# A change to a kernel

A Trainium2 kernel in raw Bass. Each change is traced through the code before it is run; then its result is given, and at the end why.

## The inputs

From the reference program:

~~~python
kernel_name = 'mk_seq_preln_d1_jaxref_r8_fcc31f'
_drawn_inputs = setup_inputs
def setup_inputs(seed: int=0):
    np.random.seed(seed)
    _w = jnp.asarray
    def _L0_attn_setup():
        import jax, jax.numpy as jnp
        import numpy as np
        B, T, C = (64, 32, 128)
        N_HEAD, HEAD_SIZE, KV_RANK = (16, 64, 128)
        BLOCK_SIZE = 32
        key = jax.random.key(seed)
        ks = jax.random.split(key, 5)
        HD = N_HEAD * HEAD_SIZE
        def init(k, shape):
            fan_in = shape[0]
            bound = 1.0 / np.sqrt(fan_in)
            return jax.random.uniform(k, shape, jnp.float32, -bound, bound)
        return {'x': jax.random.normal(ks[0], (B, T, C), jnp.float32), 'w_kv_down': init(ks[1], (C, KV_RANK)), 'w_kv_up': init(ks[2], (KV_RANK, 2 * HD)), 'w_q': init(ks[3], (C, HD)), 'w_out': init(ks[4], (HD, C))}
    _L0_attn_in = _L0_attn_setup()
    def _L0_ffn_setup():
        import jax, jax.numpy as jnp
        import numpy as np
        D_MODEL = 128
        HIDDEN = 512
        NUM_EXPERTS = 8
        TOP_K = 2
        DEPTH = 12
        DEPTH_SCALE = 1.0 / np.sqrt(DEPTH)
        key = jax.random.key(seed)
        k_x, k_r, k_g, k_u, k_d = jax.random.split(key, 5)
        s_in = 1.0 / np.sqrt(D_MODEL)
        s_hid = 1.0 / np.sqrt(HIDDEN)
        return {'x': jax.random.normal(k_x, (2, 256, D_MODEL), dtype=jnp.float32), 'Wr': jax.random.normal(k_r, (D_MODEL, NUM_EXPERTS), dtype=jnp.float32) * s_in, 'Wg': jax.random.normal(k_g, (NUM_EXPERTS, D_MODEL, HIDDEN), dtype=jnp.float32) * s_in, 'Wu': jax.random.normal(k_u, (NUM_EXPERTS, D_MODEL, HIDDEN), dtype=jnp.float32) * s_in, 'Wd': jax.random.normal(k_d, (NUM_EXPERTS, HIDDEN, D_MODEL), dtype=jnp.float32) * s_hid}
    _L0_ffn_in = _L0_ffn_setup()
    _d = {'L0_attn_x': _L0_attn_in['x'], 'L0_attn_w_kv_down': _L0_attn_in['w_kv_down'], 'L0_attn_w_kv_up': _L0_attn_in['w_kv_up'], 'L0_attn_w_q': _L0_attn_in['w_q'], 'L0_attn_w_out': _L0_attn_in['w_out'], 'L0_ffn_Wr': _L0_ffn_in['Wr'], 'L0_ffn_Wg': _L0_ffn_in['Wg'], 'L0_ffn_Wu': _L0_ffn_in['Wu'], 'L0_ffn_Wd': _L0_ffn_in['Wd']}
    _x0 = _d['L0_attn_x']
    _d['L0_attn_x'] = jax.random.normal(jax.random.fold_in(jax.random.key(seed), 1), (8, 512, 128), dtype=_x0.dtype)
    del _x0
    return _d
def setup_inputs(seed=0):
    import zlib
    import numpy as np
    out = dict(_drawn_inputs(seed))
    spreads = {}
    factors = {'L0_attn_w_q': 6.597}
    for name, (base, spread) in spreads.items():
        noise = np.random.default_rng([zlib.crc32(name.encode()), seed]).standard_normal(out[name].shape)
        drawn = base * np.exp(spread * noise) if base else spread * noise
        out[name] = jnp.asarray(drawn.astype(out[name].dtype))
    for name, factor in factors.items():
        out[name] = (out[name] * factor).astype(out[name].dtype)
    return out
~~~

## The kernel

This version passes the check below. Parts that the changes do not touch are left out, as marked.

~~~python
from contextlib import ExitStack
import numpy as np
import concourse.bass as bass
from concourse import mybir
F32 = mybir.dt.float32
F32R = mybir.dt.float32r
BF16 = mybir.dt.bfloat16
I32 = mybir.dt.int32
U32 = mybir.dt.uint32
ALU = mybir.AluOpType
ACT = mybir.ActivationFunctionType
AX = mybir.AxisListType
P = 128
B, T, C = 8, 512, 128
NT = T // P
NH, HD = 16, 64
NP = NH // 2
R = 128
NTOK = B * T
TILES = NTOK // P
RING = 4
E, HID, K = 8, 512, 2
HC = HID // P
STEPS = B * NP
REGION = NTOK
XB = 4
FILLS = NP
ORDER = [1, 0, 2, 3]
POS = {i: k for k, i in enumerate(ORDER)}
ROW = C + 2
# ... lines 31 to 43 stand in the diff
MASKED = -1e30
BIG = 3e38
RANK_COL, TOTAL_COL = 64, 128
FAR = 2 * NTOK
def seen(eng, sem, count):
    if not isinstance(count, int) or count > 0:
        eng.wait_ge(sem, count)
def first_slot(t):
    return 2 * t if t < WIDE else t + WIDE
def tile_of(j):
    return j // 2 if j < BROAD else j - WIDE
def slots_of(t):
    return range(first_slot(t), first_slot(t + 1))
def landings(j):
    return 16 * (j // RING + 1) if j >= 0 else 0
def layer(nc, x, w_down, w_up, w_q, w_out, Wr, Wg, Wu, Wd, out):
    ctx = ExitStack()
    with ctx:
        def sb(name, shape, dt=F32):
            return ctx.enter_context(nc.sbuf_tensor(name, shape, dt))
        def sem(name):
            return ctx.enter_context(nc.semaphore(name))
        rows_dram = nc.dram_tensor("routed_rows", [E * REGION + P, ROW], F32).ap()
        X = sb("X", [P, TILES, C])
# ... lines 68 to 70 left out
        W_ffn = sb("W_ffn", [P, E, 2 * HID])
# ... lines 72 to 119 left out
        tiles_of = sb("tiles_of", [1, 3, 4 + E])
        ends = sb("ends", [1, 2, 4 + E])
        done = sb("done", [1, 2, 1 + E])
        jump = sb("jump", [1, E])
        table_f = sb("table_f", [1, 3, SLOTS])
        table = sb("table", [1, 3, SLOTS], I32)
        landed = sb("landed", [1, RING * (SLOTS // RING + 2)])
        pad_row = sb("pad_row", [P, RING])
# ... lines 128 to 133 left out
        up_hi = Wb[:, :, :]
        up_lo = XT[:, :, :].rearrange("p a n -> p (a n)").rearrange("p (e n) -> p e n", e=E)
        X_flat = X[:, :, :].rearrange("p a n -> p (a n)")
# ... lines 137 to 142 stand in the diff
        silu_sb = [prob[:, q * T:(q + 1) * T] for q in range(2)]
        h_sb = [prob[:, (2 + q) * T:(3 + q) * T] for q in range(2)]
        hT_sb = [PT[:, a, 0, :, :].rearrange("p i q -> p (i q)") for a in range(2)]
        eo_sb = [o[:, q * C:(q + 1) * C] for o in (prob[:, 4 * T:5 * T], y_sb) for q in range(RING)]
        w_up_sb = W_ffn[:, 0:2, :].rearrange("p a n -> p (a n)")
        w_q_sb = W_ffn[:, 2, :]
        w_down_sb = W_ffn[:, 4, 0:R]
        Wq, Wk, Wv = ([Wb[:, a, :] for a in blocks] for blocks in ((2, 3), (6, 7), (0, 4)))
        low_ps = ctx.enter_context(nc.psum_tensor("low_ps", [P, 2 * T], F32))
        mid_ps = ctx.enter_context(nc.psum_tensor("mid_ps", [P, 2 * T], F32))
        top_ps = ctx.enter_context(nc.psum_tensor("top_ps", [P, 2 * T], F32))
        out_ps = ctx.enter_context(nc.psum_tensor("out_ps", [P, T], F32))
        post_ps = ctx.enter_context(nc.psum_tensor("post_ps", [P, T], F32))
# ... lines 156 to 159 left out
        def post_bank(b):
            return post_ps[:, :] if b < B - 1 else y_ps
        ROUTING = 21
# ... lines 163 to 169 stand in the diff
            return ps[:, h * T + o:h * T + o + P * (i + 1)]
        def p_pair(i):
            o = P * i * (i + 1)
# ... lines 173 to 185 left out
        def xT_ps(b):
            return post_ps[:, :] if b else low_ps[:, 0:T]
# ... lines 188 to 191 left out
        S = {n: sem(n) for n in (
            "stats_a", "aggr_a", "rstd_a", "xn_done", "xT_ready", "xThi_done", "xTlo_done",
            "idle_set", "wdT_ready", "wdT_copied", "kv_ready", "whi_done", "wlo_done",
            "qk_ready", "qkhi_done", "qklo_done", "v_ready", "v_copied", "s_ready", "max_done", "exp_done", "inv_done", "norm_done",
            "t0_ready", "t1_ready", "t2_ready", "t3_ready", "t0_copied", "t1_copied", "t2_copied", "t3_copied",
            "y_ready", "y_copied", "out_ready",
# ... lines 198 to 204 stand in the diff
        def _(sp):
            def load_x(b):
                sp.dma_start(X[:, b * NT:(b + 1) * NT, :],
                             x[b * T:(b + 1) * T, :].rearrange("(t p) c -> p t c", p=P)).then_inc(x_in[b], 16)
            def load_up(name, o):
                sp.dma_start(w_up_sb[:, o:o + T], w_up[:, o:o + T]).then_inc(w_in[name], 16)
            def load_q(name, o):
                sp.dma_start(w_q_sb[:, o:o + T], w_q[:, o:o + T]).then_inc(w_in[name], 16)
            sp.dma_start(w_down_sb, w_down).then_inc(w_in["down"], 16)
# ... lines 214 to 221 left out
            sp.dma_start(Wo_sb[:, :, :], w_out.rearrange("(g d) c -> d g c", d=P)).then_inc(wo_in, 16)
            for b in range(2, B):
                load_x(b)
            sp.dma_start(Wr_sb[:, :], Wr).then_inc(S["wr_in"], 16)
            sp.wait_ge(S["wlo_done"], 6)
            for e in range(E):
                sp.dma_start(W_ffn[:, e, 0:HID], Wg[e, :, :]).then_inc(S["ffn_up_in"], 16)
                sp.dma_start(W_ffn[:, e, HID:2 * HID], Wu[e, :, :]).then_inc(S["ffn_up_in"], 16)
            sp.wait_ge(S["rows_written"], 16 * (FILLS + 1))
            for e in range(E):
                sp.dma_start(W_dn[:, e, :, :], Wd[e, :, :].rearrange("(h p) c -> p h c", p=P)).then_inc(S["ffn_down_in"], 16)
            def store_x(b):
                sp.wait_ge(S["x2_done"], b + 1)
                sp.dma_start(out[b * T:(b + 1) * T, :].rearrange("(t p) c -> p t c", p=P),
                             X[:, b * NT:(b + 1) * NT, :]).then_inc(S["x_out"] if b < COUNTED else S["x_late"], 16)
            for b in range(B - 1):
                store_x(b)
            def load_tile(t):
                q, wide = t % RING, t < WIDE
                top = E * REGION - PAIR if wide else E * REGION
                row = nc.sync.value_load(table[0:1, 1, bass.ds(first_slot(t), 1)], min_val=0, max_val=top)
                n = PAIR if wide else P
                src = rows_dram[bass.ds(nc.sync.snap(row), n), :].rearrange("(a p) r -> p a r", p=P)
                seen(sp, S["meta_done"], 2 * (t - RING + 1))
                sp.dma_start(x_in_tile[q][:, 0:n // P, :], src).then_inc(S[f"x_tile_in{q}"], 16)
# ... lines 247 to 261 stand in the diff
                sp.wait_ge(S[f"eo_out{q}"], 16 * len(range(q, SLOTS, RING)))
        @block.gpsimd
        def _(pool):
# ... lines 265 to 268 left out
            nc.gpsimd.memset(base_e[:, :], float(np.e))
            nc.gpsimd.memset(W_dn[:, :, :, :].rearrange("p e h c -> p (e h c)")[:, 0:8 * ROW], 0.0).then_inc(S["zero_tile"], 1)
# ... lines 271 to 284 left out
            nc.gpsimd.iota(const_i[:, 0:SLOTS], pattern=[[1, SLOTS]], base=0, channel_multiplier=0).then_inc(consts, 1)
            pool.wait_ge(consts, 11)
            nc.gpsimd.tensor_copy(slot_id[:, :], const_i[:, 0:SLOTS]).then_inc(consts, 1)
            pool.wait_ge(consts, 12)
            nc.gpsimd.iota(const_i[:, 0:K * NT], pattern=[[0, K], [P, NT]], base=-FAR - T, channel_multiplier=1).then_inc(consts, 1)
            pool.wait_ge(consts, 13)
            nc.gpsimd.tensor_copy(dest[:, :, :].rearrange("p k t -> p (k t)"), const_i[:, 0:K * NT]).then_inc(consts, 1)
            pool.wait_ge(consts, 14)
            nc.gpsimd.iota(const_i[:, 0:RING], pattern=[[P, RING]], base=NTOK, channel_multiplier=1).then_inc(consts, 1)
            pool.wait_ge(consts, 15)
            nc.gpsimd.tensor_copy(pad_row[:, :], const_i[:, 0:RING]).then_inc(consts, 1)
            pool.wait_ge(consts, 16)
            nc.gpsimd.iota(const_i[:, 0:RING * (SLOTS // RING + 2)], pattern=[[16, SLOTS // RING + 2], [0, RING]], base=-16, channel_multiplier=0).then_inc(consts, 1)
            pool.wait_ge(consts, 17)
            nc.gpsimd.tensor_copy(landed[:, :], const_i[0:1, 0:RING * (SLOTS // RING + 2)]).then_inc(consts, 1)
            pool.wait_ge(consts, 5)
            def pre_rstd(b):
                seen(pool, S["aggr_a"], NT * b + NT)
                nc.gpsimd.tensor_tensor(rstd_a[:, :], mv_a[:, :, 1], eps[:, :], ALU.add).then_inc(S["rstd_a"], 1)
                seen(pool, S["rstd_a"], 2 * b + 1)
                nc.gpsimd.tensor_tensor(rstd_a[:, :], rstd_a[:, :], power[:, :], ALU.pow).then_inc(S["rstd_a"], 1)
            def pre_norm(b):
                seen(pool, S["rstd_a"], 2 * b + 2)
                for t in range(NT):
                    nc.gpsimd.tensor_scalar(xn_sb[t], X[:, NT * b + t, :],
                                            mv_a[:, t, 0:1], rstd_a[:, t:t + 1], ALU.subtract, ALU.mult).then_inc(S["xn_done"], 1)
            def post_xn2(b):
# ... lines 312 to 314 left out
                for t in range(NT):
                    nc.gpsimd.tensor_scalar(routed[:, 0, t, 0:C], X[:, NT * b + t, :],
                                            mv[:, t, 0:1], rstd[:, t:t + 1], ALU.subtract, ALU.mult).then_inc(S["xn2_done"], 1)
# ... lines 318 to 322 left out
            def post_rstd(b):
                seen(pool, S["stats2"], 8 * b + 8)
                nc.gpsimd.tensor_tensor(rstd[:, 0:NT], mv[:, 0:NT, 1], eps[:, :], ALU.add).then_inc(S["rstd2"], 1)
                seen(pool, S["rstd2"], 2 * b + 1)
                nc.gpsimd.tensor_tensor(rstd[:, 0:NT], rstd[:, 0:NT], power[:, 0:NT], ALU.pow).then_inc(S["rstd2"], 1)
            def post_scatter(b, first, end):
# ... lines 329 to 331 left out
                for k, t in [(k, t) for k in range(K) for t in range(NT)][first:end]:
                    nc.gpsimd.indirect_dma_start(
                        out=rows_dram, out_offset=bass.IndirectOffsetOnAxis(ap=row_i[:, k, t:t + 1], axis=0),
                        in_=routed[:, k, t, :], in_offset=None).then_inc(S["rows_written"] if b < COUNTED else S["rows_late"], 16)
# ... lines 336 to 342 left out
            def fill_last():
                nc.gpsimd.dma_start(rows_dram[E * REGION:E * REGION + P, :],
                                    W_dn[:, :, :, :].rearrange("p e h c -> p (e h c)")[:, 0:ROW]).then_inc(S["rows_written"], 16)
# ... lines 346 to 370 left out
            for m in range(1, B - 1):
                for k in range(1, NP + 1):
                    step(NP * m + k, k, pre=m + 1, post=m - 1)
# ... lines 374 to 387 stand in the diff
                nc.gpsimd.indirect_dma_start(
                    out=out, out_offset=bass.IndirectOffsetOnAxis(ap=meta_row[:, spot:spot + 1], axis=0),
                    in_=eo_sb[spot], in_offset=None, bounds_check=NTOK + RING * P - 1, oob_is_err=True,
                    compute_op=ALU.add).then_inc(S[f"eo_out{q}"], 16)
            def late(j):
# ... lines 393 to 395 left out
                if j == 7:
                    post_gap(B - 1)
                if 12 <= j < 12 + K * NT:
# ... lines 399 to 414 stand in the diff
            nc.scalar.activation(wdT[:, :], post_ps[:, 0:P], ACT.Copy).then_inc(S["wdT_copied"], 1)
            def w_hi(W, half, ps=None):
                if ps is None:
                    act.wait_ge(w_in[f"q{half}"], 16)
                    ps = w_q_sb[:, half * T:(half + 1) * T]
                nc.scalar.activation(W[0][:, half * T:(half + 1) * T], ps, ACT.Copy).then_inc(S["whi_done"], 1)
            def pre_hi(b):
                seen(act, S["xT_ready"], b + 1)
                nc.scalar.activation(XT[:, 0, b * T:(b + 1) * T], xT_ps(b), ACT.Copy).then_inc(S["xThi_done"], 1)
# ... lines 424 to 427 left out
            def qk_hi(n):
                for a in range(2):
                    seen(act, S["qk_ready"], 2 * n + a + 1)
                    nc.scalar.activation(qk_sb[:, 0, a, :], mid_ps[:, a * T:(a + 1) * T], ACT.Copy).then_inc(S["qkhi_done"], 1)
            def y_copy(n):
                seen(act, S["y_ready"], n + 1)
                nc.scalar.activation(y_sb[:, :], y_ps, ACT.Copy).then_inc(S["y_copied"], 1)
# ... lines 435 to 439 left out
            def t3_copy(n):
                seen(act, S["t3_ready"], n + 1)
                nc.scalar.activation(pt_sb(3), pt_ps(3), ACT.Copy).then_inc(S["t3_copied"], 1)
            def v_copy(n, half, t, bank=0):
                seen(act, S["v_ready"], n + 1)
                nc.scalar.activation(v_sb[:, half, t, :], mid_ps[:, bank * T:(bank + 1) * T], ACT.Copy).then_inc(S["v_copied"], 1)
            def step(n, k, cur=True, nxt=True, pre=None, post=None, v=True):
# ... lines 447 to 458 left out
                    pre_hi(pre)
                if post is not None and k == 4:
                    post_xn2T(post)
# ... lines 462 to 471 stand in the diff
                    t3_copy(n)
            def split_hi(e):
                act.wait_ge(S["ffn_up_in"], 32 * E)
                if e in (0, 4):
                    act.wait_ge(S["v_ready"], B * NP)
                if e in (2, 3, 6, 7):
                    act.wait_ge(S["qk_ready"], 2 * STEPS)
                nc.scalar.activation(up_hi[:, e, :], W_ffn[:, e, :], ACT.Copy).then_inc(S["split_hi"], 1)
            def post_out(b):
                seen(act, S["out_ready"], NP * (b + 1))
                nc.scalar.activation(outT[:, :], out_ps[:, :], ACT.Copy).then_inc(S["outT_copied"], 1)
            def post_xn2T(b):
                seen(act, S["xn2T_ready"], b + 1)
                nc.scalar.activation(xn2T[:, :], post_bank(b), ACT.Copy).then_inc(S["xn2T_copied"], 1)
                seen(act, S["xn2_done"], 4 * b + 4)
                nc.scalar.activation(routed[:, 1, :, 0:C], routed[:, 0, :, 0:C], ACT.Copy).then_inc(S["rows_copied"], 1)
# ... lines 488 to 500 left out
            w_hi(Wv, 1, post_ps[:, :])
# ... lines 502 to 504 left out
            w_hi(Wk, 1, post_ps[:, :])
            t3_copy(0)
            w_hi(Wq, 1)
            for k in range(1, NP + 1):
                step(k, k, pre=1)
# ... lines 510 to 520 stand in the diff
                e = nc.scalar.snap(nc.scalar.value_load(table[0:1, 0, bass.ds(first_slot(tile_of(j)), 1)], min_val=0, max_val=E - 1))
                if j == DIRECT:
                    act.wait_ge(S["split_lo"], E)
                seen(act, S["g_ready"], j - 1)
                seen(act, S["u_ready"], j - 1)
                for part in range(2):
                    nc.scalar.activation(half_up[j % 2][:, part, :, :], up_halves[part][:, bass.ds(e, 1), j % 2, :, :].rearrange("p e b n -> p (e b) n"),
                                         ACT.Copy).then_inc(S["unit_copied"], 1)
# ... lines 529 to 535 stand in the diff
                seen(act, S["h_done"], j - 1)
                nc.scalar.activation(silu_sb[j % 2], g_ps[j % 2], ACT.Silu).then_inc(S["silu_done"], 1)
            def tile_hT(j):
                i = j - BROAD
                seen(act, S["hT_ready"], i + 1)
                seen(act, S["eo_ready"], i - 1)
                nc.scalar.activation(hT_sb[i % 2][:, :], out_ps[:, :], ACT.Copy).then_inc(S["hT_copied"], 1)
            def turn(j):
# ... lines 544 to 555 stand in the diff
                    tile_silu(j)
            def late(j):
                if j == 0:
# ... lines 559 to 566 left out
            y_copy(STEPS - 1)
# ... lines 568 to 571 left out
        def _(dve):
# ... lines 573 to 582 left out
            def pre_norm(b):
                seen(dve, S["rstd_a"], 2 * b + 2)
                for t in range(NT):
                    nc.vector.tensor_scalar(xn_sb[t], X[:, NT * b + t, :],
                                            mv_a[:, t, 0:1], rstd_a[:, t:t + 1], ALU.subtract, ALU.mult).then_inc(S["xn_done"], 1)
            def pre_lo(b):
                seen(dve, S["xThi_done"], b + 1)
                o = slice(b * T, (b + 1) * T)
                nc.vector.tensor_tensor(XT[:, 1, o], xT_ps(b), XT[:, 0, o].bitcast(F32), ALU.subtract).then_inc(S["xTlo_done"], 1)
            pre_stats(0)
            pre_norm(0)
            def w_lo(W, half, count, ps):
                dve.wait_ge(S["whi_done"], count)
                o = slice(half * T, (half + 1) * T)
                nc.vector.tensor_tensor(W[1][:, o], ps, W[0][:, o].bitcast(F32), ALU.subtract).then_inc(S["wlo_done"], 1)
# ... lines 598 to 614 left out
            def qk_lo(n):
                for a in range(2):
                    seen(dve, S["qkhi_done"], 2 * n + a + 1)
                    nc.vector.tensor_tensor(qk_sb[:, 1, a, :], mid_ps[:, a * T:(a + 1) * T], qk_sb[:, 0, a, :].bitcast(F32),
                                            ALU.subtract).then_inc(S["qklo_done"], 1)
            def step(n, k, cur=True, nxt=True, pre=None, post=None):
# ... lines 621 to 643 left out
                    post_weights(post)
                if cur:
                    inv(n, 3)
# ... lines 647 to 655 stand in the diff
                if n == 1:
                    w_lo(Wk, 1, 5, post_ps[:, :])
                if post is not None and k == 2:
# ... lines 659 to 666 left out
            def tab(ins):
                tabled[0] += 1
                ins.then_inc(S["tabling"], 1)
                dve.wait_ge(S["tabling"], tabled[0])
# ... lines 671 to 675 left out
            def count_tiles(to):
                tab(nc.vector.tensor_scalar(count_i[:, :], count[:, :], float(P - 1), None, ALU.add))
                tab(nc.vector.tensor_single_scalar(count_i[:, :], count_i[:, :], 7, op=ALU.arith_shift_right))
                tab(nc.vector.tensor_copy(to, count_i[:, :]))
            def count_pairs(to):
# ... lines 681 to 684 left out
            def pass_experts(first, end):
                shape = [1, end - first, E - 1]
                tab(nc.vector.tensor_tensor(past[:, first:end, :], slot_id[0:1, 0:end - first].unsqueeze(2).to_broadcast(shape),
                                            ends[:, 0, 4:3 + E].unsqueeze(1).to_broadcast(shape), ALU.is_ge))
                tab(nc.vector.tensor_tensor(jumps[:, first:end, :], past[:, first:end, :],
                                            jump[:, 0:E - 1].unsqueeze(1).to_broadcast(shape), ALU.mult))
            def place_slots(first, end):
                tab(nc.vector.tensor_reduce(table_f[:, 0, first:end], past[:, first:end, :], AX.X, ALU.add))
                tab(nc.vector.tensor_reduce(table_f[:, 1, first:end], jumps[:, first:end, :], AX.X, ALU.add))
                tab(nc.vector.scalar_tensor_tensor(table_f[:, 1, first:end], slot_id[0:1, 0:end - first], float(P), table_f[:, 1, first:end],
                                                   ALU.mult, ALU.add))
            def order_slots(first, end):
                tab(nc.vector.memset(table_f[:, 2, first:first + 1], 1.0))
                tab(nc.vector.tensor_tensor(table_f[:, 2, first + 1:end], table_f[:, 0, first + 1:end], table_f[:, 0, first:end - 1], ALU.not_equal))
                tab(nc.vector.scalar_tensor_tensor(table_f[:, 2, first:end], table_f[:, 2, first:end], 16.0, landed[:, first + 3:end + 3],
                                                   ALU.mult, ALU.add))
                tab(nc.vector.tensor_scalar(table_f[:, 2, first:end], table_f[:, 2, first:end], 16.0, None, ALU.max))
                nc.vector.tensor_copy(table[:, :, first:end], table_f[:, :, first:end]).then_inc(S["table_done"], 1)
            def table_early(n):
                if n == STEPS - 8:
                    dve.wait_ge(S["x_out"], 16 * COUNTED)
                    count_rows()
                    count_pairs(tiles_of[:, 0, 4:4 + E])
                if n == STEPS - 7:
# ... lines 709 to 726 stand in the diff
                if k == 2:
                    tab(nc.vector.tensor_tensor(jump[:, 0:E - 1], done[:, 1, 1:E], tiles_of[:, 1, 4:3 + E], ALU.subtract))
                    tab(nc.vector.tensor_scalar(jump[:, 0:E - 1], jump[:, 0:E - 1], float(P), float(REGION), ALU.mult, ALU.add))
                    pass_experts(first, end)
                if k == 3:
                    place_slots(first, end)
                if k == 4:
                    tab(nc.vector.tensor_scalar(jump[:, E - 1:E], done[:, 1, 0:1], float(P), None, ALU.mult))
                    tab(nc.vector.tensor_scalar(table_f[:, 1, first:end], table_f[:, 1, first:end], jump[:, E - 1:E], float(E * REGION),
# ... lines 736 to 745 stand in the diff
                    .then_inc(S["split_lo"], 1)
            def post_x2(b):
                seen(dve, S["outT_ready"], b + 1)
                xs = X[:, 4 * b:4 * b + 4, :].rearrange("p a c -> p (a c)")
                nc.vector.tensor_tensor(xs, post_bank(b), xs, ALU.add).then_inc(S["x2_done"], 1)
# ... lines 751 to 763 left out
            def post_choose(b):
# ... lines 765 to 770 left out
                nc.vector.tensor_tensor(gap[:, :], top[:, :, 1], top[:, :, 0], ALU.subtract).then_inc(S["gap_done"], 1)
# ... lines 772 to 794 left out
            def post_weights(b):
                nc.vector.tensor_scalar(dest[:, :, :], dest[:, :, :], float(T), None, ALU.add).then_inc(S["dest_done"], 1)
# ... lines 797 to 808 left out
            nc.vector.memset(tiles_of[:, :, :], 0.0).then_inc(S["base_set"], 1)
            nc.vector.memset(ends[:, :, :], 0.0).then_inc(S["base_set"], 1)
            nc.vector.memset(done[:, :, :], 0.0).then_inc(S["base_set"], 1)
            nc.vector.tensor_scalar(base[:, :], expert_id[:, 0, :], float(REGION), None, ALU.mult).then_inc(S["base_set"], 1)
# ... lines 813 to 820 left out
            w_lo(Wv, 0, 3, post_ps[:, :])
            inv(0, 3)
            qk_lo(1)
            w_lo(Wv, 1, 4, post_ps[:, :])
# ... lines 825 to 827 left out
                step(k, k, pre=1)
            for m in range(1, B - 1):
                for k in range(1, NP + 1):
# ... lines 831 to 842 stand in the diff
                first, n = first_slot(t), len(slots_of(t))
                spot, q = first % SPOTS, first % RING
                seen(dve, S[f"x_tile_in{t % RING}"], landings(t))
                for j in slots_of(t):
                    seen(dve, S["gated"], j - SPOTS + 1)
                    seen(dve, S[f"eo_out{j % RING}"], landings(j - SPOTS))
                nc.vector.tensor_copy(meta_w[:, spot:spot + n], x_in_tile[t % RING][:, 0:n, C]).then_inc(S["meta_done"], 1)
                nc.vector.scalar_tensor_tensor(meta_row[:, spot:spot + n], x_in_tile[t % RING][:, 0:n, C + 1], float(FAR), pad_row[:, q:q + n],
                                               ALU.add, ALU.min).then_inc(S["meta_done"], 1)
            def tile_h(j):
                seen(dve, S["silu_done"], j + 1)
                seen(dve, S["u_ready"], j + 1)
                seen(dve, S["down_ready"], min(j - 1, BROAD))
                seen(dve, S["hT_ready"], j - 1 - BROAD)
                nc.vector.tensor_tensor(h_sb[j % 2], u_ps[j % 2], silu_sb[j % 2], ALU.mult).then_inc(S["h_done"], 1)
            def tile_eo(t):
                if t < WIDE:
                    seen(dve, S["down_ready"], 2 * t + 2)
                    ps = eo_ps[t % 2]
                else:
                    seen(dve, S["eo_ready"], t - WIDE + 1)
                    ps = eo_ps[0]
                seen(dve, S["meta_done"], 2 * (t + 1))
                for r, j in enumerate(slots_of(t)):
                    spot = j % SPOTS
                    nc.vector.tensor_scalar(eo_sb[spot], ps[:, r * C:(r + 1) * C], meta_w[:, spot:spot + 1], None, ALU.mult).then_inc(S["eo_done"], 1)
            def turn(j):
# ... lines 870 to 885 stand in the diff
                    split_lo(7)
                    post_stats(B - 1)
                    post_aggr(B - 1)
# ... lines 889 to 891 left out
                    post_chosen(B - 1)
                if j == 10:
                    post_rows(B - 1)
# ... lines 895 to 909 stand in the diff
        @block.tensor
        def _(pe):
            def idle(ps, n):
# ... lines 913 to 918 left out
            nc.tensor.transpose(post_ps[:, 0:P], w_down_sb, ident[:, :]).then_inc(S["wdT_ready"], 1)
# ... lines 920 to 928 left out
            def pre_T(b, x2=0):
                seen(pe, S["xn_done"], NT * b + NT)
                seen(pe, S["x2_done"], x2)
                for t in range(NT):
                    last = nc.tensor.transpose(xT_ps(b)[:, t * P:(t + 1) * P], xn_sb[t], ident[:, :])
                last.then_inc(S["xT_ready"], 1)
            def project(n, pair, b):
# ... lines 936 to 940 left out
                for a, W in enumerate((Wq, Wk)):
                    last = passes(mid_ps[:, a * T:(a + 1) * T], [w[:, pair * P:(pair + 1) * P] for w in W],
                                  [XT[:, part, b * T:(b + 1) * T] for part in range(2)], True, True)
                    last.then_inc(S["qk_ready"], 1)
# ... lines 945 to 949 left out
            def scores(n, i):
# ... lines 951 to 958 left out
                for k, (a, b) in enumerate(((0, 0), (0, 1), (1, 0))):
                    for h in range(2):
                        d = slice(h * HD, (h + 1) * HD)
                        last = nc.tensor.matmul(scores_at(i, h), qk_sb[d, a, 0, i * P:(i + 1) * P], qk_sb[d, b, 1, 0:P * (i + 1)],
                                                start=(k == 0), stop=(k == 2))
                last.then_inc(S["s_ready"], 1)
            def transposes(n, i):
# ... lines 966 to 971 left out
                for h in range(2):
                    for j in range(i + 1):
                        last = nc.tensor.transpose(pt_ps(i)[:, h, j, :], p_at(i, h)[:, j * P:(j + 1) * P], ident[:, :])
                last.then_inc(S[f"t{i}_ready"], 1)
            def values(n, pair, cur):
# ... lines 977 to 981 left out
                for j in range(NT):
                    for h in range(2):
                        last = nc.tensor.matmul(y_ps[h * HD:(h + 1) * HD, j * P:T], v_sb[:, half, j, o + h * HD:o + (h + 1) * HD],
                                                PT[:, h, j, j:NT, :].rearrange("p i q -> p (i q)"), start=(j == 0), stop=(j == NT - 1))
                last.then_inc(S["y_ready"], 1)
# ... lines 987 to 990 left out
            def step(m, k, cur=True, nxt=True, pre=None, post=None, v=True):
# ... lines 992 to 1010 left out
                if n == STEPS - 1:
                    pe.wait_ge(S["table_done"], 1)
# ... lines 1013 to 1025 left out
            def post_out(b):
                seen(pe, S["outT_copied"], b + 1)
                seen(pe, S["routing"], ROUTING * (b - 1) + 14)
                for t in range(NT):
                    last = nc.tensor.transpose(post_bank(b)[:, t * P:(t + 1) * P], outT[:, t * P:(t + 1) * P], ident[:, :])
                last.then_inc(S["outT_ready"], 1)
            def post_xn2T(b, pre=None):
# ... lines 1033 to 1036 left out
                for t in range(NT):
                    last = nc.tensor.transpose(post_bank(b)[:, t * P:(t + 1) * P], routed[:, 0, t, 0:C], ident[:, :])
                last.then_inc(S["xn2T_ready"], 1)
            def post_logits(b):
                pe.wait_ge(S["wr_in"], 16)
                seen(pe, S["xn2T_copied"], b + 1)
                for t in range(NT):
                    last = nc.tensor.matmul(post_bank(b)[:, t * E:(t + 1) * E], xn2T[:, t * P:(t + 1) * P], Wr_sb[:, :],
                                            start=True, stop=True)
                last.then_inc(S["logits_ready"], 1)
            def post_ranks(b):
# ... lines 1048 to 1055 left out
                for t in range(NT):
                    last = nc.tensor.matmul(total, ones_bf[:, :], chosen_bf[:, t, :], start=False, stop=True, **kw)
                last.then_inc(S["ranks_ready"], 1)
# ... lines 1059 to 1080 left out
            fold("k1", post_ps[:, :], T)
# ... lines 1082 to 1084 left out
                step(0, k, pre=1)
            for m in range(1, B - 1):
                for k in range(1, NP + 1):
# ... lines 1088 to 1099 stand in the diff
                                      [half_up[j % 2][:, a, part, c * P:(c + 1) * P] for a in range(2)],
                                      [xT_tile[t % 2][:, a, :] for a in range(2)], True, True)
                    return last
                e = expert(j)
# ... lines 1104 to 1116 stand in the diff
                tile_up(j, u_ps[j % 2], 1).then_inc(S["u_ready"], 1)
            def tile_hT(j):
                i = j - BROAD
                seen(pe, S["h_done"], j + 1)
                seen(pe, S["hT_copied"], i)
                if i == 0:
                    seen(pe, S["eo_done"], BROAD - 2)
                for k in range(HC):
                    last = nc.tensor.transpose(out_ps[:, k * P:(k + 1) * P], h_sb[j % 2][:, k * P:(k + 1) * P], ident[:, :])
                last.then_inc(S["hT_ready"], 1)
            def wide_down(j, e):
# ... lines 1128 to 1131 left out
                for c in range(2):
                    for r in range(2):
                        last = nc.tensor.matmul(eo_ps[t % 2][:, r * C:(r + 1) * C], h_sb[half][:, c * PAIR + r * P:c * PAIR + (r + 1) * P],
                                                W_dn[:, bass.ds(e, 1), 2 * half + c, :].rearrange("p a c -> p (a c)"),
                                                start=(half + c + r == 0), stop=(half + c == 2), skip_group_check=True)
                last.then_inc(S["down_ready"], 1)
            def tile_down(j, e):
# ... lines 1139 to 1141 left out
                for k in range(HC):
                    last = nc.tensor.matmul(eo_ps[0][:, 0:C], hT_sb[i % 2][:, k * P:(k + 1) * P],
                                            W_dn[:, bass.ds(e, 1), k, :].rearrange("p a c -> p (a c)"),
                                            start=(k == 0), stop=(k == HC - 1))
                last.then_inc(S["eo_ready"], 1)
# ... lines 1147 to 1151 left out
            def turn(j):
# ... lines 1153 to 1163 left out
                if j:
                    (wide_down if j <= BROAD else tile_down)(j - 1, expert(j - 1))
            def late(j):
                if j == 1:
                    post_out(B - 1)
                if j == 5:
                    post_xn2T(B - 1)
                if j == 6:
# ... lines 1172 to 1186 stand in the diff
            project_out(STEPS - 1, NP - 1)
            pe.wait_ge(S["ffn_down_in"], 16 * E)
            for j in range(1, SLOTS + 1):
                turn(j)
                late(j)
_INS = {"L0_attn_x": (NTOK, C), "L0_attn_w_kv_down": None, "L0_attn_w_kv_up": None, "L0_attn_w_q": None,
# ... lines 1193 to 1207 left out
~~~

## The check

Each version is built for the chip and then run in the instruction-level simulator with its race detector on. The run must end, and the outputs must be finite and agree with the reference within bounds. A version can fail by a data race, a semaphore race, a deadlock, NaN or inf, wrong values, a read of memory that it has not written, or a refusal by the build. The simulator fills memory that was never written with NaN and refuses most reads of bytes that still belong to an earlier tile. The race detector takes semaphore waits and drains, with what follows from them, as order. Queue order serves between TensorE's matmuls and transposes, except in the row-tile case below; on another engine it does not order a compute instruction's write after an earlier compute instruction's read, whatever the distance. It also counts as data races, when nothing orders them, two engines on one PSUM bank and 32-partition quadrant, reads included; two matmuls from different row tiles of one tiling mode into one bank and quadrant; and two Pool instructions in which different Q7 cores both read or both write the same 16 partitions, the cores being counted from each operand's start partition. A wait on an engine's compute instruction covers its earlier compute instructions. Most reads of SBUF or PSUM bytes last written under another tensor's name are refused, padding included.

## Change 1, to the kernel above

~~~diff
--- before.py
+++ after.py
@@ -31,13 +31,11 @@
 PAIR = 2 * P
 SLOTS = (NTOK * K + E * (P - 1)) // P
 COUNTED = B - 2
-EARLY = 32
-WIDE = 25
+WIDE = 16
 BROAD = 2 * WIDE
 ALL = WIDE + SLOTS - BROAD
 SPOTS = 2 * RING
-assert COUNTED * T * K - E * (PAIR - 1) > (EARLY // 2 - 1) * PAIR
-assert NTOK * K - E * (PAIR - 1) > (WIDE - 1) * PAIR
+assert COUNTED * T * K - E * (PAIR - 1) > (WIDE - 1) * PAIR
 SCALE = HD ** -0.5
 DEPTH_SCALE = 12 ** -0.5
 EPS = 1e-5
@@ -137,6 +135,8 @@
         x_in_tile = [X_flat[:, q * 2 * ROW:(q + 1) * 2 * ROW].rearrange("p (a r) -> p a r", a=2) for q in range(RING)]
         past, jumps = (X_flat[0:1, o:o + SLOTS * (E - 1)].rearrange("p (j e) -> p j e", e=E - 1) for o in (3 * T, 4 * T))
         xT_tile = [xT_sb[:, q, :, :] for q in range(2)]
+        xT_plain = X_flat[:, 2 * ROW * RING:2 * ROW * RING + PAIR]
+        w_plain = X_flat[:, 2 * ROW * RING + PAIR:2 * ROW * RING + PAIR + 2 * HID]
         half_up = [qk_sb[:, q, :, :].rearrange("p a (b n) -> p a b n", b=2) for q in range(2)]
         up_halves = [w.rearrange("p e (b h n) -> p e h b n", b=2, h=2) for w in (up_hi, up_lo)]
         ffn_halves = W_ffn[:, :, :].rearrange("p e (b h n) -> p e h b n", b=2, h=2)
@@ -163,7 +163,7 @@
         SCATTERS = {7: (0, 3), 8: (3, 6), 1: (6, 8)}
         SPLIT_HI = {STEPS - 22: [1], STEPS - 14: [5], STEPS - 3: [0], STEPS - 2: [4, 2], STEPS - 1: [6]}
         SPLIT_LO = {STEPS - 20: [1], STEPS - 12: [5], STEPS - 2: [0]}
-        DIRECT = 4
+        PLAIN, DIRECT = 2, 4
         SPLIT_ORDER = [1, 5, 0, 4, 2, 6, 3, 7]
         def scores_at(i, h):
             ps, o = [(mid_ps, 384), (low_ps, 0), (mid_ps, 0), (top_ps, 0)][i]
@@ -198,7 +198,7 @@
             "outT_copied", "outT_ready", "x2_done", "stats2", "rstd2", "xn2_done", "xn2T_ready", "xn2T_copied", "rows_copied",
             "logits_ready", "routing", "chosen_done", "gap_done", "gap_exp_done", "ranks_ready", "rows_done", "rows_written", "rows_late", "dest_done", "base_set", "gated",
             "wr_in", "zero_tile", "ffn_up_in", "ffn_down_in", "table_done", "tabling", "split_hi", "split_lo",
-            "x_tile_in0", "x_tile_in1", "x_tile_in2", "x_tile_in3", "x_tile_T", "x_hi", "x_lo", "unit_hi", "unit_lo", "unit_copied", "meta_done", "g_ready", "u_ready", "silu_done", "h_done",
+            "x_tile_in0", "x_tile_in1", "x_tile_in2", "x_tile_in3", "x_tile_T", "w_plain", "x_plain", "x_hi", "x_lo", "unit_hi", "unit_lo", "unit_copied", "meta_done", "g_ready", "u_ready", "silu_done", "h_done",
             "hT_ready", "hT_copied", "eo_ready", "down_ready", "eo_done", "eo_out0", "eo_out1", "eo_out2", "eo_out3", "x_out", "x_late")}
         block = ctx.enter_context(nc.Block())
         @block.sync
@@ -247,15 +247,12 @@
             sp.wait_ge(S["table_done"], 1)
             sp.wait_ge(S["rows_written"], 16 * (K * NT * COUNTED + FILLS + 1))
             sp.wait_ge(S["x_out"], 16 * COUNTED)
-            for t in range(EARLY // 2):
+            for t in range(WIDE):
                 load_tile(t)
                 if t == 4:
                     store_x(B - 1)
             sp.wait_ge(S["table_done"], 2)
             sp.wait_ge(S["rows_late"], 16 * K * NT * (B - COUNTED))
-            for t in range(EARLY // 2, WIDE):
-                load_tile(t)
-            sp.wait_ge(S["table_done"], 3)
             for t in range(WIDE, ALL):
                 load_tile(t)
             for q in range(RING):
@@ -374,14 +371,15 @@
             for k in range(1, NP):
                 step(NP * (B - 1) + k, k, post=B - 2)
             post_scatter(B - 2, 3, 8)
-            def scatter_slot(j):
+            def landing_of(j):
+                return nc.gpsimd.snap(nc.gpsimd.value_load(table[0:1, 2, bass.ds(j, 1)], min_val=16, max_val=16 * (SLOTS // RING + 1)))
+            def scatter_slot(j, landing=None):
                 q, spot = j % RING, j % SPOTS
-                last = S[f"eo_out{(j - 1) % RING}"]
                 seen(pool, S[f"eo_out{(j - 2) % RING}"], landings(j - 2))
                 if j >= RING:
-                    pool.wait_ge(last, nc.gpsimd.value_load(table[0:1, 2, bass.ds(j, 1)], min_val=16, max_val=16 * (SLOTS // RING + 1)))
+                    pool.wait_ge(S[f"eo_out{(j - 1) % RING}"], landing)
                 elif j == 2:
-                    pool.wait_ge(last, 16)
+                    pool.wait_ge(S[f"eo_out{(j - 1) % RING}"], 16)
                 seen(pool, S["eo_done"], j + 1)
                 nc.gpsimd.tensor_tensor(gate_p[:, spot:spot + 1], eps[:, 0:1], eps[:, 0:1], ALU.add)\
                     .then_inc(S["gated"], 1)
@@ -399,16 +397,13 @@
                     post_scatter(B - 1, j - 12, j - 11)
             pool.wait_ge(S["table_done"], 1)
             pool.wait_ge(S["x_out"], 16 * COUNTED)
-            for j in range(EARLY):
-                scatter_slot(j)
+            for j in range(BROAD):
+                scatter_slot(j, landing_of(j) if j >= RING else None)
                 late(j)
             pool.wait_ge(S["table_done"], 2)
             pool.wait_ge(S["x_late"], 16 * (B - COUNTED))
-            for j in range(EARLY, BROAD):
-                scatter_slot(j)
-            pool.wait_ge(S["table_done"], 3)
             for j in range(BROAD, SLOTS):
-                scatter_slot(j)
+                scatter_slot(j, landing_of(j))
         @block.scalar
         def _(act):
             act.wait_ge(S["wdT_ready"], 1)
@@ -462,10 +457,11 @@
                 if post is not None and k == 5:
                     post_gap(post)
                 if n == STEPS - 1:
-                    unit_hi(0)
-                    tile_xT(0)
+                    plain_xT()
                 for e in SPLIT_HI.get(n, []):
                     split_hi(e)
+                if n == STEPS - 3:
+                    plain_weights()
                 if v:
                     v_copy(n + 3, (k + 3) % NP // NT, (k + 3) % NT)
                 if cur:
@@ -510,11 +506,16 @@
             for m in range(1, B - 1):
                 for k in range(1, NP + 1):
                     step(NP * m + k, k, pre=m + 1, post=m - 1)
+            def plain_weights():
+                act.wait_ge(S["table_done"], 1)
+                e = nc.scalar.value_load(table[0:1, 0, 0:1], min_val=0, max_val=E - 1)
+                nc.scalar.activation(w_plain, W_ffn[:, bass.ds(e, 1), :].rearrange("p e n -> p (e n)"), ACT.Copy).then_inc(S["w_plain"], 1)
+            def plain_xT():
+                seen(act, S["x_tile_T"], 1)
+                nc.scalar.activation(xT_plain, post_ps[:, 0:PAIR], ACT.Copy).then_inc(S["x_plain"], 1)
             def unit_hi(j):
                 e = nc.scalar.value_load(table[0:1, 0, bass.ds(first_slot(tile_of(j)), 1)], min_val=0, max_val=E - 1)
                 seen(act, S["s_ready"], NT * STEPS)
-                seen(act, S["g_ready"], j - 1)
-                seen(act, S["u_ready"], j - 1)
                 nc.scalar.activation(half_up[j % 2][:, 0, :, :], ffn_halves[:, bass.ds(e, 1), j % 2, :, :].rearrange("p e b n -> p (e b) n"),
                                      ACT.Copy).then_inc(S["unit_hi"], 1)
             def unit_copy(j):
@@ -529,7 +530,7 @@
             def tile_xT(t):
                 n = P * len(slots_of(t))
                 seen(act, S["x_tile_T"], t + 1)
-                seen(act, S["u_ready"], first_slot(t - 1) if t > 1 else 0)
+                seen(act, S["u_ready"], first_slot(t - 1) if t > 2 else 0)
                 nc.scalar.activation(xT_tile[t % 2][:, 0, 0:n], post_ps[:, 0:n], ACT.Copy).then_inc(S["x_hi"], 1)
             def tile_silu(j):
                 seen(act, S["g_ready"], j + 1)
@@ -544,12 +545,10 @@
                 t = tile_of(j)
                 if j == slots_of(t)[-1] and t + 1 < ALL:
                     tile_xT(t + 1)
-                if j + 1 < DIRECT:
+                if PLAIN <= j + 1 < DIRECT:
                     unit_hi(j + 1)
-                elif j + 1 < BROAD:
+                elif DIRECT <= j + 1 < BROAD:
                     unit_copy(j + 1)
-                if j == EARLY - 2:
-                    act.wait_ge(S["table_done"], 2)
                 if j > BROAD:
                     tile_hT(j - 1)
                 if j < SLOTS:
@@ -647,9 +646,6 @@
                     t_copy(n, 1)
                 if nxt:
                     qk_lo(n + 1)
-                elif n == STEPS - 1:
-                    unit_lo(0)
-                    tile_xT(0)
                 if cur:
                     t_copy(n, 2)
                     t_copy(n, 0)
@@ -709,18 +705,18 @@
                     running_sum(tiles_of[:, 0, :])
                     tab(nc.vector.tensor_scalar(jump[:, :], tiles_of[:, 0, 4:4 + E], float(-P), float(REGION), ALU.mult, ALU.add))
                 if n == STEPS - 6:
-                    pass_experts(0, EARLY)
+                    pass_experts(0, BROAD)
                 if n == STEPS - 5:
-                    place_slots(0, EARLY)
+                    place_slots(0, BROAD)
                 if n == STEPS - 4:
-                    tab(nc.vector.tensor_scalar(done[:, 0, 1:1 + E], ends[:, 0, 4:4 + E], float(EARLY), None, ALU.min))
+                    tab(nc.vector.tensor_scalar(done[:, 0, 1:1 + E], ends[:, 0, 4:4 + E], float(BROAD), None, ALU.min))
                     tab(nc.vector.tensor_tensor(done[:, 1, 0:E], done[:, 0, 1:1 + E], done[:, 0, 0:E], ALU.subtract))
-                    order_slots(0, EARLY)
-            def table_late(k, first, end):
-                final = end == SLOTS
+                    order_slots(0, BROAD)
+            def table_late(k):
+                first, end = BROAD, SLOTS
                 if k == 0:
                     count_rows()
-                    (count_tiles if final else count_pairs)(tiles_of[:, 1, 4:4 + E])
+                    count_tiles(tiles_of[:, 1, 4:4 + E])
                 if k == 1:
                     tab(nc.vector.tensor_tensor(tiles_of[:, 2, 4:4 + E], tiles_of[:, 1, 4:4 + E], done[:, 1, 0:E], ALU.subtract))
                     running_sum(tiles_of[:, 2, :])
@@ -736,10 +732,6 @@
                                                 ALU.add, ALU.min))
                 if k == 5:
                     order_slots(first, end)
-                    if not final:
-                        tab(nc.vector.tensor_scalar(done[:, 0, 1:1 + E], ends[:, 0, 4:4 + E], float(end - first), None, ALU.min))
-                        tab(nc.vector.tensor_tensor(done[:, 1, 0:E], done[:, 1, 0:E], done[:, 0, 1:1 + E], ALU.add))
-                        tab(nc.vector.tensor_tensor(done[:, 1, 0:E], done[:, 1, 0:E], done[:, 0, 0:E], ALU.subtract))
             def split_lo(e):
                 dve.wait_ge(S["split_hi"], SPLIT_ORDER.index(e) + 1)
                 nc.vector.tensor_tensor(up_lo[:, e, :], W_ffn[:, e, :], up_hi[:, e, :].bitcast(F32), ALU.subtract)\
@@ -831,12 +823,12 @@
                     step(NP * m + k, k, pre=m + 1, post=m - 1)
             def unit_lo(j):
                 e = nc.vector.value_load(table[0:1, 0, bass.ds(first_slot(tile_of(j)), 1)], min_val=0, max_val=E - 1)
-                seen(dve, S["unit_hi"], j + 1)
+                seen(dve, S["unit_hi"], j - PLAIN + 1)
                 nc.vector.tensor_tensor(half_up[j % 2][:, 1, :, :], ffn_halves[:, bass.ds(e, 1), j % 2, :, :].rearrange("p e b n -> p (e b) n"),
                                         half_up[j % 2][:, 0, :, :].bitcast(F32), ALU.subtract).then_inc(S["unit_lo"], 1)
             def tile_xT(t):
                 n = P * len(slots_of(t))
-                seen(dve, S["x_hi"], t + 1)
+                seen(dve, S["x_hi"], t)
                 nc.vector.tensor_tensor(xT_tile[t % 2][:, 1, 0:n], post_ps[:, 0:n], xT_tile[t % 2][:, 0, 0:n].bitcast(F32), ALU.subtract)\
                     .then_inc(S["x_lo"], 1)
             def tile_meta(t):
@@ -870,16 +862,18 @@
                 t = tile_of(j)
                 if j == slots_of(t)[-1] and t + 1 < ALL:
                     tile_xT(t + 1)
-                if 1 < j + 1 < DIRECT:
+                if PLAIN <= j + 1 < DIRECT:
                     unit_lo(j + 1)
                 if j < SLOTS:
                     tile_h(j)
                 if j == first_slot(t):
                     if t:
                         tile_eo(t - 1)
-                    if j < SLOTS:
-                        tile_meta(t)
+                if j < SLOTS and j == slots_of(t)[-1]:
+                    tile_meta(t)
             def late(j):
+                if j == 0:
+                    split_lo(3)
                 if j == 1:
                     post_x2(B - 1)
                 if j == 2:
@@ -895,15 +889,11 @@
                 if j == 11:
                     post_weights(B - 1)
                 if 12 <= j < 18:
-                    table_late(j - 12, EARLY, BROAD)
-                if 18 <= j < 24:
-                    table_late(j - 18, BROAD, SLOTS)
+                    table_late(j - 12)
             for k in range(1, NP):
                 step(NP * (B - 1) + k, k, nxt=k < NP - 1, post=B - 2)
             for e in (4, 2, 6):
                 split_lo(e)
-            unit_lo(1)
-            split_lo(3)
             for j in range(SLOTS + 1):
                 turn(j)
                 late(j)
@@ -1088,12 +1078,19 @@
                     step(m, k, pre=m + 1, post=m - 1)
             def tile_xT(t):
                 seen(pe, S[f"x_tile_in{t % RING}"], landings(t))
-                seen(pe, S["x_lo"], t)
+                seen(pe, S["x_plain"], min(t, 1))
+                seen(pe, S["x_lo"], t - 1)
                 for r in range(len(slots_of(t))):
                     last = nc.tensor.transpose(post_ps[:, r * P:(r + 1) * P], x_in_tile[t % RING][:, r, 0:C], ident[:, :])
                 last.then_inc(S["x_tile_T"], 1)
             def tile_up(j, dst, part):
                 t = tile_of(j)
+                if t == 0:
+                    o = part * HID + j % 2 * PAIR
+                    for c in range(2):
+                        last = nc.tensor.matmul(dst[:, c * PAIR:(c + 1) * PAIR],
+                                                w_plain[:, o + c * P:o + (c + 1) * P], xT_plain, start=True, stop=True)
+                    return last
                 if t < WIDE:
                     for c in range(2):
                         last = passes(dst[:, c * PAIR:(c + 1) * PAIR],
@@ -1104,13 +1101,16 @@
                 return passes(dst, [xT_tile[t % 2][:, a, 0:P] for a in range(2)],
                               [w[:, bass.ds(e, 1), part * HID:(part + 1) * HID].rearrange("p a n -> p (a n)") for w in (up_hi, up_lo)], True, True)
             def weights_in(j):
-                if j < DIRECT:
-                    seen(pe, S["unit_lo"], j + 1)
+                if j < PLAIN:
+                    seen(pe, S["w_plain"], 1)
+                    seen(pe, S["x_plain"], 1)
+                elif j < DIRECT:
+                    seen(pe, S["unit_lo"], j - PLAIN + 1)
                 elif j < BROAD:
                     seen(pe, S["unit_copied"], 2 * (j - DIRECT + 1))
             def tile_g(j):
                 weights_in(j)
-                seen(pe, S["x_lo"], tile_of(j) + 1)
+                seen(pe, S["x_lo"], tile_of(j))
                 seen(pe, S["h_done"], j - 1)
                 tile_up(j, g_ps[j % 2], 0).then_inc(S["g_ready"], 1)
             def tile_u(j):
@@ -1172,15 +1172,12 @@
                     post_logits(B - 1)
                 if j == 9:
                     post_ranks(B - 1)
-                if j == EARLY - 2:
+                if j == BROAD - 2:
                     pe.wait_ge(S["table_done"], 2)
-                if j == BROAD - 2:
-                    pe.wait_ge(S["table_done"], 3)
             for k in range(1, NP):
                 step(B - 1, k, nxt=k < NP - 1, post=B - 2, v=k < 5)
             load_expert(0)
             weights_in(0)
-            pe.wait_ge(S["x_lo"], 1)
             tile_u(0)
             values(STEPS - 1, NP - 1, False)
             tile_g(0)
~~~

### Trace

1. The hunks, in order.
 - Constants: `EARLY` goes, `WIDE` 25→16, so `BROAD` is 32 and `ALL` = 16+71-32 = 55.
 - New views `xT_plain`, `w_plain` of `X`. New `PLAIN = 2`. Semaphores `w_plain`, `x_plain`.
 - SP: load loops of 16 and 39 tiles; no wait for a third `table_done`.
 - Pool: `landing_of`, with the register snapped before the call.
 - ACT: `plain_weights`, `plain_xT`; `unit_hi` only for units 2 and 3; the `tile_xT` guard becomes `t > 2`; a `table_done` wait goes.
 - DVE: tile 0's `unit_lo` and `tile_xT` go; the table is built in two parts; `unit_lo`/`x_hi` counts shift; `tile_meta` moves to a tile's last slot; `split_lo(3)` moves to `late(0)`.
 - PE: tile 0 multiplies plain fp32; `x_lo` counts shift; the `x_lo` wait before `tile_u(0)` goes.

2. Table sizes. `SLOTS` = (8192+8·127)//128 = 71. The assert gives 6144-2040 = 4104 > 15·256 = 3840, so sixteen pair tiles come from the six counted batches. The early part covers slots 0..31, the late part 32..70, 39 slots. `first_slot(16)` = 32, `first_slot(55)` = 71. `order_slots` reads `landed[:, 35:74]` of 4·19 = 76 columns, in range.

3. Does the single late part need the deleted `done` update? The early part leaves `done[:, 1, 0:E]` as slots per expert among the first 32. `table_late` subtracts that from `count_tiles`, whose sum is at most 71. The deleted lines only carried a middle part into a third; nothing after slot 71 needs them.

4. `table_done` values. Early gives 1, late gives 2 at DVE `late(17)`. SP waits 2 before `load_tile(16)`; Pool waits 2 before slot 32; PE waits 2 at `late(30)`, the same distance from the boundary as the old `EARLY - 2`. ACT's reads in `unit_hi`/`unit_copy` stop at unit 31, slot 30, so its lost wait guarded nothing that remains.

5. Who owns the bytes of the new views? 2·130·4 = 1040, so `xT_plain` is columns 1040..1295 and `w_plain` 1296..2319. These are `X` batches 2 to 4. The DMA ring `x_in_tile` ends at 1040. `past` is 1536..2032 and `jumps` 2048..2544 on partition 0: an overlap with `w_plain`.

6. First side of the overlap: `plain_weights` waits `table_done` 1 before writing. DVE used `past` at `STEPS - 6` and `STEPS - 5`, before that increment; a wait on an engine's instruction covers earlier ones. The same DVE stream waited `x_out` 96, so the stores of batches 0..5 have ended. Pool's reads of these batches in `post_xn2` are covered by ACT's own wait `xn2_done` 4b+4.
 Second side: `pass_experts(32, 71)` runs at DVE `late(14)`. By then `tile_h(1)` waited `u_ready` 2, and silu waited `g_ready` 2, so PE has read `w_plain`. Ordered on both sides.

7. Can ACT's wait at `n == STEPS - 3` deadlock? DVE increments in its step `STEPS - 4`. The hidden lines of the steps do not show its exact place, but the printed waits of a DVE step (`qkhi_done` for n+1) belong to ACT's preceding step. No printed cycle appears. `ffn_up_in` is already met by `split_hi(0)`, issued just before.

8. Values of tile 0. `o = part * HID + j % 2 * PAIR` for unit 1, up part: 512+256 = 768, then +128 for c = 1. `ffn_halves` maps (b=1, h=1) to 512+256 as well. Each matmul has K=128, M=128, N=256, fp32 in SBUF, output columns 0..255 and 256..511 of one bank. Each is start and stop at once; by the Trainium skill's PSUM page a second start clears bits, not data, so the first half stays. `w_plain` holds the expert of slot 0, as before.

9. Shifted counts. Tile 1 is the first to raise `x_hi` and `x_lo`. DVE waits `x_hi` t; PE `tile_g` waits `x_lo` tile_of(j): tile 1 needs 1. PE `tile_xT(1)` overwrites `post_ps` after `x_plain` 1; `tile_xT(2)` after `x_lo` 1; `tile_xT(54)` after 53. Unit 2 waits `unit_lo` 1, unit 3 waits 2, which `j - PLAIN + 1` gives.

10. Buffers reused early? ACT's `tile_xT(2)` writes `xT_tile[0]` with no `u_ready` wait, but tile 0 never used it. `tile_xT(3)` waits `first_slot(2)` = 4, so units 2 and 3 are done. `unit_hi(2)` and `unit_hi(3)` are the first users of `half_up[0]` and `half_up[1]`; `s_ready` 256 covers the scores' reads and, through PE, `qk_lo`'s writes. `unit_copy(4)` still waits `g_ready` 3 and `u_ready` 3.

11. `tile_meta` at the last slot. For t = 0 it runs at j = 1; `tile_eo(0)` comes at j = 2, after it. For t = 15, j = 31; narrow tiles have first = last, and `tile_eo(t-1)` precedes. `load_tile(t+4)` relies on meta to cover PE's transposes of tile t: for tile 0, DVE's `u_ready` wait in `tile_h(0)` covers them. Meta's `gated` wait at j = 31 is 24, which needs slot 23, tile 11, already emitted at j = 24. No cycle.

12. Pool's landing. For j = 5, same expert: `landed[8]` = 16, giving 16; changed expert: 32. Slot 32 has the forced 1: 16·(35//4)-16+16 = 128 = `landings(31)`. The top value is 288, equal to `max_val`. Loading before the `j - 2` wait changes no ordering, since the table is already awaited.

13. The removed `pe.wait_ge(S["x_lo"], 1)` before `tile_u(0)`. It also ordered PE after DVE's `t_copy(1)` of the last step. Could `u_ps[0]` be the bank that copy reads? The PSUM aliases and the waits inside `transposes` are left out. `tile_u(0)` was already placed ahead of DVE's copies 2 and 0 and ACT's `t3_copy`, and its slot stands where the next step's `scores` would fill `mid_ps`. ACT's `x_plain` and PE's own transposes still cover scores and exponentials. The printed lines show no conflict, though they do not exclude one.

14. `split_lo(3)` in DVE `late(0)` waits `split_hi` 7; ACT reaches that without DVE's later turns. `unit_copy(4)` waits `split_lo` 8, with expert 7's share still at DVE's later `late`, before anything that needs unit 4.

15. Weighing. No certain fault was found. The riskiest new access is `w_plain` over `past`/`jumps` and old `X` batches, closed by `act.wait_ge(S["table_done"], 1)` and later by `u_ready` in `tile_h`. The residue is step 13, a possible bank conflict on hidden lines. The forecast is a pass.

Verdict before the run: it passes the check (chance of passing: 73 in 100).

### Result

The version failed with a data race.

~~~text
PsumBankConflict: PSUM bank conflict (core 0): DVE READ(out_ps) and the earlier PE WRITE(out_ps) both use PSUM bank 6, partitions 0-31, and nothing orders them: the earlier instruction is PE instruction #4733 and engine DVE is only synchronized with PE instructions through #4728.
Prior Instruction I-16097 :  PE Matmult out=[dt.float32@out_ps_set+384:[[512, 128], [1, 128]]] in=[dt.float32@ident_set:[[128, 128], [1, 128]], dt.float32@prob_set+1408:[[2560, 128], [1, 128]]] start_tensor_calc=True stop_tensor_calc=True is_transpose=True tile_size=(128, 128) tile_position=(0, 0)  update:S[hT_ready]++1
Current Instruction I-9070 : DVE TensorScalarPtr wait:S[meta_done]>=32 out=[dt.float32@y_sb_set+256:[[512, 128], [1, 128]]] in=[dt.float32@out_ps_set:[[512, 128], [1, 128]], dt.float32@meta_w_set+6:[[8, 128], [1, 1]]] op0=AluOpType.mult reverse0=False op1=AluOpType.bypass reverse1=False apply_transpose=False is_tensor_scalar_addr=False is_scalar_tensor_tensor=False is_tensor_tensor_scan=False negate_second_output=False  update:S[eo_done]++1
~~~

## Trying a fix

The DVE read waits `meta_done` 32 = 2·(15+1) and uses `meta_w` column 6, so it is slot 30 in `tile_eo(15)`; its operand shows that `eo_ps[1]` is `out_ps`. The PE write into `out_ps`, from `prob` column 1408 (`h_sb[0]`, k = 3), is `tile_hT(32)`, i = 0. Its `h_done` wait of 33 ends with `tile_h(32)`, which DVE issues before `tile_eo(15)`. Its `eo_done` wait is `BROAD - 2` = 30, which covers tiles 0..14. With `WIDE` 25 the last pair tile, 24, lay in `eo_ps[0]`, and 48 covered tile 23. `WIDE = 16` makes the last tile odd and sets off the fault. The wait must cover tile 15 as well: `eo_done` 32 = `BROAD`, placed in `tile_hT` because that write takes the bank over.

~~~diff
--- before.py
+++ after.py
@@ -1121,5 +1121,5 @@
                 seen(pe, S["hT_copied"], i)
                 if i == 0:
-                    seen(pe, S["eo_done"], BROAD - 2)
+                    seen(pe, S["eo_done"], BROAD)
                 for k in range(HC):
                     last = nc.tensor.transpose(out_ps[:, k * P:(k + 1) * P], h_sb[j % 2][:, k * P:(k + 1) * P], ident[:, :])
~~~

`eo_done` 32 follows both reads by `tile_eo(15)`, so the transposes come after them. A deadlock would need `down_ready` 32 to follow this wait; but `tile_eo(15)` already waits for that count, and the reported race shows it does not cover the transposes, so `wide_down(31)` precedes them. Tile 15's meta is earlier in DVE's stream. The residue is a second fault among the narrow tiles or the late table, which this one may hide. Chance of passing: 86 in 100.

The patched version passed the check.

The run confirms that `eo_done` 32 orders the four transposes of `tile_hT(32)` after both reads of `tile_eo(15)`, with no deadlock and no second fault behind it; the patched version was not run on a chip. The patch cures the fault and leaves the rest of the change in place. It gives up the overlap of those transposes with tile 15's reads, which the shared bank forbids.

## Why change 1 failed

A wait that guards a reused bank must cover the bank's last reader. `BROAD - 2` leaves out the last pair tile, which is right only when that tile lies in the other bank, that is, when `WIDE` is odd. The printed line `ps = eo_ps[t % 2]` sets that parity, and 25 met it.

A chip can be harmed: where the two accesses overlap in time, the Trainium skill's PSUM page gives `PSUM_COLLISION` and wrong reads for a TensorE write against a VectorE read of one bank and quadrant, and the sums may be overwritten before they are read.

The trace in hindsight. No step visited `tile_hT`. Step 2 recounted table sizes for the new `WIDE`, and step 11 followed `tile_eo` at the boundary only for `meta_w`, saying "narrow tiles have first = last, and `tile_eo(t-1)` precedes". That DVE order says nothing about PE, and no step asked whether other counts derived from `BROAD` still held.

The printed code was enough to raise the question. The definition of `eo_ps` is left out, but a wait on `eo_done` in front of a write to `out_ps` points to the alias.

Step 13's residue, the `u_ps[0]` place, is not the reported conflict; the patched version keeps that removal and passes, so the checker found nothing there. Step 15 therefore ranked the wrong place as the residue.

To carry over. When a constant that sets the length of a two-buffer phase changes, recompute every wait count derived from it, and check which of the two buffers the last trip lands in, parity included.
